# Peeled first and last passes, phase-grouped Vector work per slot, and a last tile loaded, mixed and stored in pieces

A Trainium2 kernel in raw Bass, reviewed for correctness before it was run.

## The reference

~~~python
import numpy as np
import jax
import jax.numpy as jnp
def _softmax(x, axis=-1):
    return jax.nn.softmax(x, axis=axis)
def _gelu(x):
    return jax.nn.gelu(x, approximate=True)
def _silu(x):
    return jax.nn.silu(x)
def _sigmoid(x):
    return jax.nn.sigmoid(x)
def _layernorm(x, axis=-1, eps=1e-5):
    m = jnp.mean(x, axis=axis, keepdims=True)
    v = jnp.var(x, axis=axis, keepdims=True)
    return (x - m) / jnp.sqrt(v + eps)
def _scatter_add(tgt, idx, src, axis=0):
    return tgt.at[idx].add(src)
def _segment_sum(src, seg, n):
    return jax.ops.segment_sum(src, seg, n)
kernel_name = 'mk_rec_standalone_d1_rec_27464e'
def setup_inputs(seed: int = 0):
    np.random.seed(seed)
    _w = jnp.asarray
    def _rec_inputs():
        import jax
        import jax.numpy as jnp
        _rk = jax.random.key(seed)
        r_initial = -0.000125008 + 0.999885 * jax.random.normal(jax.random.fold_in(_rk, 1), (16384, 2048), jnp.float32)
        r_X = -1.52775e-05 + 0.999936 * jax.random.normal(jax.random.fold_in(_rk, 2), (16384, 2048), jnp.float32)
        return r_initial, r_X
    r_initial, r_X = _rec_inputs()
    def _L0_rec_setup():
        import jax, jax.numpy as jnp
        import numpy as np
        B, D = (16384, 2048)
        key = jax.random.key(seed)
        k1, k2, k3 = jax.random.split(key, 3)
        stdv = 1.0 / np.sqrt(D)
        initial = jax.random.normal(k1, (B, D), dtype=jnp.float32)
        X = jax.random.normal(k2, (B, D), dtype=jnp.float32)
        alphas = jax.random.uniform(k3, (D, 1), dtype=jnp.float32, minval=-stdv, maxval=stdv)
        bias = jnp.zeros((D,), dtype=jnp.float32)
        return {'initial': initial, 'X': X, 'alphas': alphas, 'bias': bias}
    _L0_rec_all = _L0_rec_setup()
    _L0_rec_in = {k: v for k, v in _L0_rec_all.items() if k in ('alphas', 'bias', )}
    del _L0_rec_all
    return {
        "r_initial": r_initial,
        "r_X": r_X,
        "L0_rec_alphas": _L0_rec_in["alphas"],
        "L0_rec_bias": _L0_rec_in["bias"],
    }
def reference(r_initial, r_X, L0_rec_alphas, L0_rec_bias):
    import jax
    import jax.numpy as jnp
    def _L0_rec_ref(initial, X, alphas, bias):
        import jax, jax.numpy as jnp
        import numpy as np
        B, D = (16384, 2048)
        scale = X @ alphas
        return initial * scale + X + bias
    y = _L0_rec_ref(r_initial, r_X, L0_rec_alphas, L0_rec_bias)
    return y
_drawn_inputs = setup_inputs
def setup_inputs(seed=0):
    import zlib
    import numpy as np
    out = dict(_drawn_inputs(seed))
    spreads = {'L0_rec_bias': (0.0, 0.1)}
    factors = {}
    for name, (base, spread) in spreads.items():
        noise = np.random.default_rng([zlib.crc32(name.encode()), seed]).standard_normal(out[name].shape)
        drawn = base * np.exp(spread * noise) if base else spread * noise
        out[name] = jnp.asarray(drawn.astype(out[name].dtype))
    for name, factor in factors.items():
        out[name] = (out[name] * factor).astype(out[name].dtype)
    return out
~~~

## The kernel before

This version passed the check below.

~~~python
from contextlib import ExitStack
import concourse.bass as bass
from concourse import mybir
from concourse.alu_op_type import AluOpType as ALU
F32 = mybir.dt.float32
PARTITIONS = 128
ROWS = 2
SLOTS = 4
BANK = 512
DMA_DONE = 16
def rec_scale_program(nc, initial, X, alphas, bias, out):
    B, D = X.shape
    TILE_ROWS = PARTITIONS * ROWS
    TILES = B // TILE_ROWS
    BANKS = D // BANK
    assert B % TILE_ROWS == 0 and D % BANK == 0 and TILES % SLOTS == 0 and 2 * BANKS <= 8
    PASSES = TILES // SLOTS
    with ExitStack() as ctx:
        def sbuf(name, shape):
            return ctx.enter_context(nc.sbuf_tensor(name, shape, F32))
        def sem(name):
            return ctx.enter_context(nc.semaphore(name))
        x_tiles = sbuf("x_tiles", [PARTITIONS, SLOTS, ROWS, D])
        init_tiles = sbuf("init_tiles", [PARTITIONS, SLOTS, ROWS, D])
        products = sbuf("products", [PARTITIONS, D])
        scales = sbuf("scales", [PARTITIONS, SLOTS, ROWS])
        ones = sbuf("ones", [1, PARTITIONS])
        alphas_row = sbuf("alphas_row", [1, D])
        bias_row = sbuf("bias_row", [1, D])
        alphas_all = ctx.enter_context(nc.psum_tensor("alphas_all", [PARTITIONS, D], F32))
        bias_all = ctx.enter_context(nc.psum_tensor("bias_all", [PARTITIONS, D], F32))
        alphas_loaded, bias_loaded = sem("alphas_loaded"), sem("bias_loaded")
        ones_ready = sem("ones_ready")
        alphas_spread, bias_spread = sem("alphas_spread"), sem("bias_spread")
        x_loaded = [sem(f"x_loaded{s}") for s in range(SLOTS)]
        init_loaded = [sem(f"init_loaded{s}") for s in range(SLOTS)]
        stored = [sem(f"stored{s}") for s in range(SLOTS)]
        dots_done = sem("dots_done")
        shifts_done = sem("shifts_done")
        mixes_done = sem("mixes_done")
        def x_dram(row0):
            return X[bass.ds(row0, TILE_ROWS), :].rearrange("(p r) d -> p r d", p=PARTITIONS)
        def init_dram(row0):
            return initial[bass.ds(row0, TILE_ROWS), :].rearrange("(p r) d -> p r d", p=PARTITIONS)
        def out_dram(row0):
            return out[bass.ds(row0, TILE_ROWS), :].rearrange("(p r) d -> p r d", p=PARTITIONS)
        block = ctx.enter_context(nc.Block())
        @block.sync
        def _(sp):
            sp.dma_start(alphas_row[:], alphas.rearrange("d a -> a d")).then_inc(alphas_loaded, DMA_DONE)
            sp.dma_start(bias_row[:], bias.rearrange("(a d) -> a d", a=1)).then_inc(bias_loaded, DMA_DONE)
            for s in range(SLOTS):
                sp.dma_start(x_tiles[:, s], x_dram(s * TILE_ROWS)).then_inc(x_loaded[s], DMA_DONE)
                sp.dma_start(init_tiles[:, s], init_dram(s * TILE_ROWS)).then_inc(init_loaded[s], DMA_DONE)
            with sp.Fori(1, PASSES) as n:
                for s in range(SLOTS):
                    row0 = n * (SLOTS * TILE_ROWS) + s * TILE_ROWS
                    sp.wait_ge(mixes_done, n * (SLOTS * ROWS) + (s + 1 - SLOTS) * ROWS)
                    sp.dma_start(x_tiles[:, s], x_dram(row0)).then_inc(x_loaded[s], DMA_DONE)
                    sp.wait_ge(stored[s], n * DMA_DONE)
                    sp.dma_start(init_tiles[:, s], init_dram(row0)).then_inc(init_loaded[s], DMA_DONE)
        @block.tensor
        def _(pe):
            pe.wait_ge(ones_ready, 1)
            pe.wait_ge(alphas_loaded, DMA_DONE)
            for b in range(BANKS):
                cols = slice(b * BANK, (b + 1) * BANK)
                nc.tensor.matmul(alphas_all[:, cols], ones[:], alphas_row[:, cols],
                                 start=True, stop=True).then_inc(alphas_spread, 1)
            pe.wait_ge(bias_loaded, DMA_DONE)
            for b in range(BANKS):
                cols = slice(b * BANK, (b + 1) * BANK)
                nc.tensor.matmul(bias_all[:, cols], ones[:], bias_row[:, cols],
                                 start=True, stop=True).then_inc(bias_spread, 1)
        @block.vector
        def _(dve):
            nc.vector.memset(ones[:], 1.0).then_inc(ones_ready, 1)
            dve.wait_ge(alphas_spread, BANKS)
            dve.wait_ge(bias_spread, BANKS)
            with dve.Fori(0, PASSES) as n:
                for s in range(SLOTS):
                    dve.wait_ge(x_loaded[s], n * DMA_DONE + DMA_DONE)
                    for r in range(ROWS):
                        done = n * (SLOTS * ROWS) + (s * ROWS + r)
                        nc.vector.tensor_tensor_reduce(
                            out=products[:], in0=x_tiles[:, s, r], in1=alphas_all[:], scale=1.0,
                            scalar=0.0, op0=ALU.mult, op1=ALU.add,
                            accum_out=scales[:, s, r:r + 1]).then_inc(dots_done, 1)
                        nc.vector.tensor_tensor(x_tiles[:, s, r], x_tiles[:, s, r], bias_all[:],
                                                ALU.add).then_inc(shifts_done, 1)
                        if r == 0:
                            dve.wait_ge(init_loaded[s], n * DMA_DONE + DMA_DONE)
                        dve.wait_ge(dots_done, done + 1)
                        dve.wait_ge(shifts_done, done + 1)
                        nc.vector.scalar_tensor_tensor(
                            out=init_tiles[:, s, r], in0=init_tiles[:, s, r],
                            scalar=scales[:, s, r:r + 1], in1=x_tiles[:, s, r],
                            op0=ALU.mult, op1=ALU.add).then_inc(mixes_done, 1)
        @block.scalar
        def _(act):
            with act.Fori(0, PASSES) as n:
                for s in range(SLOTS):
                    act.wait_ge(mixes_done, n * (SLOTS * ROWS) + (s + 1) * ROWS)
                    act.dma_start(out_dram(n * (SLOTS * TILE_ROWS) + s * TILE_ROWS),
                                  init_tiles[:, s]).then_inc(stored[s], DMA_DONE)
            for s in range(SLOTS):
                act.wait_ge(stored[s], PASSES * DMA_DONE)
_INS = ['r_initial', 'r_X', 'L0_rec_alphas', 'L0_rec_bias']
_OUTS = [((16384, 2048), 'float32')]
def kernel(**inputs):
    import numpy as _np
    import concourse.bacc as _bacc
    from concourse import mybir as _mybir
    from concourse.bass_utils import run_bass_kernel_spmd as _run
    nc = _bacc.Bacc("TRN2", target_bir_lowering=False, num_devices=1)
    arrays, args = {}, []
    for name in _INS:
        a = _np.ascontiguousarray(inputs[name])
        arrays[f"in_{name}_dram"] = a
        args.append(nc.dram_tensor(f"in_{name}_dram", a.shape, _mybir.dt.from_np(a.dtype), kind="ExternalInput").ap())
    for i, (shape, dtype) in enumerate(_OUTS):
        dt = _mybir.dt.from_np(_np.dtype(dtype))
        args.append(nc.dram_tensor(f"out_{i}_dram", shape, dt, kind="ExternalOutput").ap())
    rec_scale_program(nc, *args)
    r = _run(nc, [arrays], core_ids=[0])
    got = tuple(r.results[0][f"out_{i}_dram"] for i in range(len(_OUTS)))
    return got[0]
~~~

## The change

The version shortens both ends of the pipeline while keeping the four-slot ring of 256-row tiles in between. The first dot products start as soon as alphas are spread over PSUM, without waiting for the bias. The last tile's `initial` is loaded, mixed and stored in four pieces, so the final loads, Vector work and stores overlap. Within a slot the Vector engine runs both dot products, then both bias additions, then both mixes, so each result has time to land before its reader needs it.

~~~diff
--- before.py
+++ after.py
@@ -6,15 +6,17 @@
 PARTITIONS = 128
 ROWS = 2
 SLOTS = 4
 BANK = 512
+PIECES = 2
 DMA_DONE = 16
 def rec_scale_program(nc, initial, X, alphas, bias, out):
     B, D = X.shape
     TILE_ROWS = PARTITIONS * ROWS
     TILES = B // TILE_ROWS
     BANKS = D // BANK
-    assert B % TILE_ROWS == 0 and D % BANK == 0 and TILES % SLOTS == 0 and 2 * BANKS <= 8
+    assert B % TILE_ROWS == 0 and D % BANK == 0 and D % PIECES == 0 and TILES % SLOTS == 0
+    assert 2 * BANKS <= 8
     PASSES = TILES // SLOTS
     with ExitStack() as ctx:
         def sbuf(name, shape):
             return ctx.enter_context(nc.sbuf_tensor(name, shape, F32))
@@ -33,33 +35,49 @@
         ones_ready = sem("ones_ready")
         alphas_spread, bias_spread = sem("alphas_spread"), sem("bias_spread")
         x_loaded = [sem(f"x_loaded{s}") for s in range(SLOTS)]
         init_loaded = [sem(f"init_loaded{s}") for s in range(SLOTS)]
+        last_init_loaded = [sem(f"last_init_loaded{i}") for i in range(ROWS * PIECES)]
+        last_stored = sem("last_stored")
+        last_mixes_done = sem("last_mixes_done")
         stored = [sem(f"stored{s}") for s in range(SLOTS)]
         dots_done = sem("dots_done")
         shifts_done = sem("shifts_done")
         mixes_done = sem("mixes_done")
-        def x_dram(row0):
-            return X[bass.ds(row0, TILE_ROWS), :].rearrange("(p r) d -> p r d", p=PARTITIONS)
-        def init_dram(row0):
-            return initial[bass.ds(row0, TILE_ROWS), :].rearrange("(p r) d -> p r d", p=PARTITIONS)
-        def out_dram(row0):
-            return out[bass.ds(row0, TILE_ROWS), :].rearrange("(p r) d -> p r d", p=PARTITIONS)
+        def tile_of(dram, row0):
+            return dram[bass.ds(row0, TILE_ROWS), :].rearrange("(p r) d -> p r d", p=PARTITIONS)
+        LAST = SLOTS - 1
+        LAST_ROW0 = (TILES - 1) * TILE_ROWS
+        PIECE = D // PIECES
+        def piece(c):
+            return slice(c * PIECE, (c + 1) * PIECE)
         block = ctx.enter_context(nc.Block())
         @block.sync
         def _(sp):
+            def load_again(n, s):
+                row0 = n * (SLOTS * TILE_ROWS) + s * TILE_ROWS
+                sp.wait_ge(mixes_done, n * (SLOTS * ROWS) + (s + 1 - SLOTS) * ROWS)
+                sp.dma_start(x_tiles[:, s], tile_of(X, row0)).then_inc(x_loaded[s], DMA_DONE)
+                sp.wait_ge(stored[s], n * DMA_DONE)
+                sp.dma_start(init_tiles[:, s], tile_of(initial, row0)).then_inc(init_loaded[s], DMA_DONE)
             sp.dma_start(alphas_row[:], alphas.rearrange("d a -> a d")).then_inc(alphas_loaded, DMA_DONE)
             sp.dma_start(bias_row[:], bias.rearrange("(a d) -> a d", a=1)).then_inc(bias_loaded, DMA_DONE)
             for s in range(SLOTS):
-                sp.dma_start(x_tiles[:, s], x_dram(s * TILE_ROWS)).then_inc(x_loaded[s], DMA_DONE)
-                sp.dma_start(init_tiles[:, s], init_dram(s * TILE_ROWS)).then_inc(init_loaded[s], DMA_DONE)
-            with sp.Fori(1, PASSES) as n:
+                sp.dma_start(x_tiles[:, s], tile_of(X, s * TILE_ROWS)).then_inc(x_loaded[s], DMA_DONE)
+                sp.dma_start(init_tiles[:, s], tile_of(initial, s * TILE_ROWS)).then_inc(init_loaded[s], DMA_DONE)
+            with sp.Fori(1, PASSES - 1) as n:
                 for s in range(SLOTS):
-                    row0 = n * (SLOTS * TILE_ROWS) + s * TILE_ROWS
-                    sp.wait_ge(mixes_done, n * (SLOTS * ROWS) + (s + 1 - SLOTS) * ROWS)
-                    sp.dma_start(x_tiles[:, s], x_dram(row0)).then_inc(x_loaded[s], DMA_DONE)
-                    sp.wait_ge(stored[s], n * DMA_DONE)
-                    sp.dma_start(init_tiles[:, s], init_dram(row0)).then_inc(init_loaded[s], DMA_DONE)
+                    load_again(n, s)
+            for s in range(SLOTS - 1):
+                load_again(PASSES - 1, s)
+            sp.wait_ge(mixes_done, (TILES - SLOTS) * ROWS)
+            sp.dma_start(x_tiles[:, LAST], tile_of(X, LAST_ROW0)).then_inc(x_loaded[LAST], DMA_DONE)
+            sp.wait_ge(stored[LAST], (PASSES - 1) * DMA_DONE)
+            for r in range(ROWS):
+                for c in range(PIECES):
+                    sp.dma_start(init_tiles[:, LAST, r, piece(c)],
+                                 tile_of(initial, LAST_ROW0)[:, r, piece(c)]).then_inc(
+                                     last_init_loaded[r * PIECES + c], DMA_DONE)
         @block.tensor
         def _(pe):
             pe.wait_ge(ones_ready, 1)
             pe.wait_ge(alphas_loaded, DMA_DONE)
@@ -73,39 +91,79 @@
                 nc.tensor.matmul(bias_all[:, cols], ones[:], bias_row[:, cols],
                                  start=True, stop=True).then_inc(bias_spread, 1)
         @block.vector
         def _(dve):
+            def dots(n, s):
+                dve.wait_ge(x_loaded[s], n * DMA_DONE + DMA_DONE)
+                for r in range(ROWS):
+                    nc.vector.tensor_tensor_reduce(
+                        out=products[:], in0=x_tiles[:, s, r], in1=alphas_all[:], scale=1.0,
+                        scalar=0.0, op0=ALU.mult, op1=ALU.add,
+                        accum_out=scales[:, s, r:r + 1]).then_inc(dots_done, 1)
+            def shifts(s):
+                for r in range(ROWS):
+                    nc.vector.tensor_tensor(x_tiles[:, s, r], x_tiles[:, s, r], bias_all[:],
+                                            ALU.add).then_inc(shifts_done, 1)
+            def mixes(n, s):
+                dve.wait_ge(init_loaded[s], n * DMA_DONE + DMA_DONE)
+                for r in range(ROWS):
+                    slices = n * (SLOTS * ROWS) + (s * ROWS + r + 1)
+                    dve.wait_ge(dots_done, slices)
+                    dve.wait_ge(shifts_done, slices)
+                    nc.vector.scalar_tensor_tensor(
+                        out=init_tiles[:, s, r], in0=init_tiles[:, s, r],
+                        scalar=scales[:, s, r:r + 1], in1=x_tiles[:, s, r],
+                        op0=ALU.mult, op1=ALU.add).then_inc(mixes_done, 1)
+            def mix_last():
+                dve.wait_ge(dots_done, TILES * ROWS)
+                dve.wait_ge(shifts_done, TILES * ROWS)
+                for r in range(ROWS):
+                    for c in range(PIECES):
+                        dve.wait_ge(last_init_loaded[r * PIECES + c], DMA_DONE)
+                        nc.vector.scalar_tensor_tensor(
+                            out=init_tiles[:, LAST, r, piece(c)], in0=init_tiles[:, LAST, r, piece(c)],
+                            scalar=scales[:, LAST, r:r + 1], in1=x_tiles[:, LAST, r, piece(c)],
+                            op0=ALU.mult, op1=ALU.add).then_inc(last_mixes_done, 1)
             nc.vector.memset(ones[:], 1.0).then_inc(ones_ready, 1)
             dve.wait_ge(alphas_spread, BANKS)
+            dots(0, 0)
             dve.wait_ge(bias_spread, BANKS)
-            with dve.Fori(0, PASSES) as n:
+            shifts(0)
+            mixes(0, 0)
+            for s in range(1, SLOTS):
+                dots(0, s)
+                shifts(s)
+                mixes(0, s)
+            with dve.Fori(1, PASSES - 1) as n:
                 for s in range(SLOTS):
-                    dve.wait_ge(x_loaded[s], n * DMA_DONE + DMA_DONE)
-                    for r in range(ROWS):
-                        done = n * (SLOTS * ROWS) + (s * ROWS + r)
-                        nc.vector.tensor_tensor_reduce(
-                            out=products[:], in0=x_tiles[:, s, r], in1=alphas_all[:], scale=1.0,
-                            scalar=0.0, op0=ALU.mult, op1=ALU.add,
-                            accum_out=scales[:, s, r:r + 1]).then_inc(dots_done, 1)
-                        nc.vector.tensor_tensor(x_tiles[:, s, r], x_tiles[:, s, r], bias_all[:],
-                                                ALU.add).then_inc(shifts_done, 1)
-                        if r == 0:
-                            dve.wait_ge(init_loaded[s], n * DMA_DONE + DMA_DONE)
-                        dve.wait_ge(dots_done, done + 1)
-                        dve.wait_ge(shifts_done, done + 1)
-                        nc.vector.scalar_tensor_tensor(
-                            out=init_tiles[:, s, r], in0=init_tiles[:, s, r],
-                            scalar=scales[:, s, r:r + 1], in1=x_tiles[:, s, r],
-                            op0=ALU.mult, op1=ALU.add).then_inc(mixes_done, 1)
+                    dots(n, s)
+                    shifts(s)
+                    mixes(n, s)
+            for s in range(SLOTS):
+                dots(PASSES - 1, s)
+                shifts(s)
+                if s < LAST:
+                    mixes(PASSES - 1, s)
+            mix_last()
         @block.scalar
         def _(act):
-            with act.Fori(0, PASSES) as n:
+            def store(n, s):
+                act.wait_ge(mixes_done, n * (SLOTS * ROWS) + (s + 1) * ROWS)
+                act.dma_start(tile_of(out, n * (SLOTS * TILE_ROWS) + s * TILE_ROWS),
+                              init_tiles[:, s]).then_inc(stored[s], DMA_DONE)
+            with act.Fori(0, PASSES - 1) as n:
                 for s in range(SLOTS):
-                    act.wait_ge(mixes_done, n * (SLOTS * ROWS) + (s + 1) * ROWS)
-                    act.dma_start(out_dram(n * (SLOTS * TILE_ROWS) + s * TILE_ROWS),
-                                  init_tiles[:, s]).then_inc(stored[s], DMA_DONE)
+                    store(n, s)
+            for s in range(SLOTS - 1):
+                store(PASSES - 1, s)
+            for r in range(ROWS):
+                for c in range(PIECES):
+                    act.wait_ge(last_mixes_done, r * PIECES + c + 1)
+                    act.dma_start(tile_of(out, LAST_ROW0)[:, r, piece(c)],
+                                  init_tiles[:, LAST, r, piece(c)]).then_inc(last_stored, DMA_DONE)
             for s in range(SLOTS):
-                act.wait_ge(stored[s], PASSES * DMA_DONE)
+                act.wait_ge(stored[s], (PASSES if s < LAST else PASSES - 1) * DMA_DONE)
+            act.wait_ge(last_stored, ROWS * PIECES * DMA_DONE)
 _INS = ['r_initial', 'r_X', 'L0_rec_alphas', 'L0_rec_bias']
 _OUTS = [((16384, 2048), 'float32')]
 def kernel(**inputs):
     import numpy as _np
~~~

## The check

The check is the build for the chip, then a run in the instruction-level simulator with its race detector on. The run must end, and the outputs must be finite and agree with the reference within bounds. The ways it can end:

A. it passes
B. a data race: two accesses to the same memory (SBUF, PSUM or DRAM) that nothing orders, a PSUM bank conflict among them
C. a semaphore race: a wait that different increments can meet, or an increment or clear that is not ordered with a wait and can change what the wait sees
D. deadlock or hang: instructions wait on each other for ever, whether the build finds the cycle, the simulator stops, or the run times out
E. NaN or inf turns up in an output or on the way
F. wrong values: finite, but they differ from the reference by more than the check allows
G. a read of memory that was never written or still holds another tile's data, or an access out of bounds
H. the build refuses the kernel: no space, an operand or instruction that the hardware rules do not allow, or a check of the builder such as low-precision accumulation
I. the chip stops the program with an error

## The review, before the run

The numbers are B = 16384, D = 2048, TILES = 64, PASSES = 16, BANKS = 4, LAST = 3, and two row slices per tile.

**Vector counts.** `dots` and `shifts` run for 4 slots in pass 0, 56 in `Fori(1, PASSES - 1)` and 4 in the last pass. Both counters therefore end at 128, which is what `mix_last` waits for. `mixes_done` receives 8 + 112 + 6 = 126. The last three whole-tile stores wait for 122, 124 and 126. `last_mixes_done` reaches 4, and its waits are 1 to 4.

**SP reloads.** For n = 15 the waits on `mixes_done` are 114, 116 and 118, then `(TILES - SLOTS) * ROWS` = 120. Each is the count after that slot's pass-14 mixes. Those mixes are the last readers of `x_tiles[:, s]`, and they had already waited for the slot's dots and shifts. `stored[LAST]` must reach 240, which the 15 stores from `Fori(0, PASSES - 1)` supply. There is no circular wait: the pass-14 store needs only `mixes_done` at 120, which needs no later load.

**DMA semaphores.** `x_loaded[s]`, `init_loaded[s]` and `stored[s]` still have one transfer in flight each, because the next one is gated by the consumer of the previous one. The four last loads have one semaphore each. The four last stores share `last_stored`, but the only wait is for the full 64, which no subset can meet. The end waits are 256 for slots 0 to 2 and 240 for slot 3, as issued.

**In-order increments.** `mixes` waits for `slices` while both dots and both shifts may be outstanding. Vector is a strict FIFO, so the first increment belongs to r = 0. The earlier version's waits on `mixes_done` relied on the same order.

**PSUM.** `dots(0, 0)` now runs while PE may still be writing `bias_all`. Each tensor is 8 KiB per partition, so `alphas_all` fills four banks and `bias_all` the other four. The Trainium skill's PSUM page makes a collision a matter of the same bank and quadrant, and no bank is shared. `shifts(0)` comes after `dve.wait_ge(bias_spread, BANKS)`.

**Read after write on Vector.** `scales` and the shifted `x_tiles` are read only after the waits on `dots_done` and `shifts_done`. In `mix_last` the two waits for 128 cover all four pieces. Pieces occupy disjoint columns of `init_tiles[:, LAST, r]`, so loading one, mixing another and storing a third do not overlap.

**Write after read on Vector.** The shift overwrites `x_tiles[:, s, r]` after the dot read it, with no wait. The earlier version did the same with adjacent instructions and passed.

**Least trusted place.** `products[:]` is a dump for the elementwise output. Previously `dve.wait_ge(dots_done, done + 1)` stood between any two writes of it. Now the two `tensor_tensor_reduce` calls in `dots` write it back to back, which is an unwaited write after write on one engine. Nothing reads `products`, so the values cannot suffer. The question is only whether the detector demands a semaphore there. The Trainium skill's VectorE page describes stale same-engine reads after writes; two writes from one in-order queue are a different case. Across slots the writes remain separated by the `dots_done` wait in `mixes`. This should be accepted, but the earlier version does not prove it.

**Shapes and bounds.** `LAST_ROW0` = 16128, and 16128 + 256 = 16384. The load and the store use the same `tile_of(...)[:, r, piece(c)]`, so rows and columns agree. Static row offsets through `bass.ds` were already in use. SBUF use is unchanged, and the semaphores number 26.

**Numerics.** Each element goes through the same operations in the same order, with the dot taken before the bias is added to X. Every read buffer is written first.

Chances: A 77%, B 14%, C 3%, D 1%, E 0.5%, F 1.5%, G 1%, H 1.5%, I 0.5%.

Forecast: A

## The result

The version failed with a data race.

~~~text
RaceCondition: Single-core race (core 0)
WRITE(products) without proper synchronization with prior op WRITE(products) which is DVE instruction #2, but this WRITE is only synchronized with DVE instructions through #1.
Prior Instruction I-156 : DVE TENSOR_TENSOR_REDUCE wait:S[x_loaded0]>=16 out=[dt.float32@products_set:[[2048, 128], [1, 2048]], dt.float32@scales_set:[[8, 128], [1, 1]]] in=[dt.float32@x_tiles_set:[[16384, 128], [1, 2048]], dt.float32@alphas_all_set:[[2048, 128], [1, 2048]], 0, 1] isa_opcode=174 verify=True op_name=TENSOR_TENSOR_REDUCE rd1_en=True subdim=0 shape=CustomDveShape.TTSS imm2=0.0 row=1 perf_max=0 stateful=False 
Current Instruction I-157 : DVE TENSOR_TENSOR_REDUCE out=[dt.float32@products_set:[[2048, 128], [1, 2048]], dt.float32@scales_set+1:[[8, 128], [1, 1]]] in=[dt.float32@x_tiles_set+2048:[[16384, 128], [1, 2048]], dt.float32@alphas_all_set:[[2048, 128], [1, 2048]], 0, 1] isa_opcode=174 verify=True op_name=TENSOR_TENSOR_REDUCE rd1_en=True subdim=0 shape=CustomDveShape.TTSS imm2=0.0 row=1 perf_max=0 stateful=False 
~~~

## The repair

A later version passed the same check. Against the failing version:

~~~diff
--- before.py
+++ after.py
@@ -24,7 +24,7 @@
             return ctx.enter_context(nc.semaphore(name))
         x_tiles = sbuf("x_tiles", [PARTITIONS, SLOTS, ROWS, D])
         init_tiles = sbuf("init_tiles", [PARTITIONS, SLOTS, ROWS, D])
-        products = sbuf("products", [PARTITIONS, D])
+        products = sbuf("products", [PARTITIONS, ROWS, D])
         scales = sbuf("scales", [PARTITIONS, SLOTS, ROWS])
         ones = sbuf("ones", [1, PARTITIONS])
         alphas_row = sbuf("alphas_row", [1, D])
@@ -96,7 +96,7 @@
                 dve.wait_ge(x_loaded[s], n * DMA_DONE + DMA_DONE)
                 for r in range(ROWS):
                     nc.vector.tensor_tensor_reduce(
-                        out=products[:], in0=x_tiles[:, s, r], in1=alphas_all[:], scale=1.0,
+                        out=products[:, r], in0=x_tiles[:, s, r], in1=alphas_all[:], scale=1.0,
                         scalar=0.0, op0=ALU.mult, op1=ALU.add,
                         accum_out=scales[:, s, r:r + 1]).then_inc(dots_done, 1)
             def shifts(s):
~~~

## Which parts matter

Each of these was run through the same check:

- only the part of the repair at lines 27 to 27 (from `products = sbuf("products", [PARTITIONS, D])`) of the failing version: was refused by the build ("AssertionError: custom_op TENSOR_TENSOR_REDUCE: free size mismatch: AP[0] has 2048 elements per partition, AP[1] has 4096 elements per partition /   line 182, in kernel: rec_scale_program(nc, *args) /   line 93, in rec_scale_program: @block.vector")
- only the part of the repair at lines 99 to 99 (from `out=products[:], in0=x_tiles[:, s, r], in1=alphas_all[:], scale=1.0,`) of the failing version: was refused by the build ("AssertionError: custom_op TENSOR_TENSOR_REDUCE: free size mismatch: AP[0] has 2048 elements per partition, AP[1] has 1 elements per partition /   line 182, in kernel: rec_scale_program(nc, *args) /   line 93, in rec_scale_program: @block.vector")

## Why

**The fault.** The change groups the Vector work by phase. `dots` runs a loop over r that issues only this:

`nc.vector.tensor_tensor_reduce(out=products[:], in0=x_tiles[:, s, r], in1=alphas_all[:], ...).then_inc(dots_done, 1)`

Both trips write all of `products`, which is one `[PARTITIONS, D]` buffer. Between them there is no wait on `dots_done`.

In the earlier version each dot was followed by a shift, then `dve.wait_ge(dots_done, done + 1)`, then the mix. The next dot therefore came after a wait that proved the previous dot complete. The regrouping moved that wait into `mixes`, after both dots. It still orders one `dots` call against the next, but no longer the two dots inside one call.

**The message.** The first Vector instruction is `nc.vector.memset(ones[:], 1.0)`. The second and third are the r = 0 and r = 1 dots of `dots(0, 0)`. The operands agree: I-156 waits for `x_loaded0` at 16 and reads `x_tiles_set` at offset 0. I-157 reads at offset 2048 and sends its sum to `scales_set+1`.

When I-157 issues, Vector knows that instruction #1 has finished. PE waited for `ones_ready` before its matmuls, and Vector waited for `alphas_spread`. Nothing says that #2 has finished, hence "only synchronized with DVE instructions through #1". The conflict is on `products` alone, because the two accumulator outputs are different columns of `scales`.

Every other call of `dots` has the same pair. The tool stopped at the first.

**The repair.** `products` becomes `[PARTITIONS, ROWS, D]`, and the dot writes `products[:, r]`. The two dots of a call now write disjoint 2048-element rows. Row r is written again only in the next `dots` call. By then `mixes` has waited for `slices` up to the second dot of the slot. The one slot without `mixes` is the last slot of the last pass, and no `dots` call follows it. The shared bytes are gone, so this removes the conflict rather than hiding it. It costs 8 KiB more per partition.

The two lines are one edit. Each alone was refused by the build with a free size mismatch: 2048 against 4096 elements with only the allocation changed, and 2048 against 1 with only the index changed. Those runs show that both are needed, but say nothing separately about the race.

A `dve.wait_ge(dots_done, ...)` between the two dots should also order them, as the earlier version's wait did. That would give up part of the back-to-back issue that the grouping brings (not run).

**What has nothing to do with it.** The peeled passes, the `bias_spread` wait moved behind `dots(0, 0)`, the four-piece last tile, and the semaphores `last_init_loaded`, `last_stored` and `last_mixes_done` are unchanged in the passing version. So is the shift that overwrites `x_tiles[:, s, r]` after the dot has read it with no wait between. The checker accepted that write after read both before the change and after the repair.

**Not settled.** No run shows what value `products` would have held, and no run isolates the detector's rule beyond this pair.

## On a chip

Probably only the checker objects: no line reads `products`, and the sums go to separate columns of `scales`, so any mixture of the two dumps would leave the output unchanged. That rests on the code; the Trainium skill's VectorE page measures stale same-engine reads after writes, not two overlapping writes, and nothing shown tests this pair on a chip.

## The review in hindsight

The review found the exact place and named the mechanism: "Now the two `tensor_tensor_reduce` calls in `dots` write it back to back, which is an unwaited write after write on one engine." It then chose A and gave B 14%.

The step that went wrong is "This should be accepted". The sentence that leads to it, "two writes from one in-order queue are a different case", is right about what was measured, but it gives no ground for acceptance. The forecast let queue order stand for a wait between the two writes, with no passing code as support. The only unwaited pair it could cite from the earlier version was a write after a read, the shift over `x_tiles`, which says nothing about a second write.

The earlier code held the clue, as the review itself noted. Any two writes of `products` there had `dve.wait_ge(dots_done, done + 1)` between them, so its pass gave no evidence for the new pair. The argument that nothing reads `products` bears on output values, not on whether the detector finds two unordered accesses.

Its other closures held: the counts, the reload waits, the PSUM bank split, the shared `last_stored` and the write after read on `x_tiles` are all unchanged in the version that passed.

## What to carry to other kernels

When a loop body is regrouped into phases, list every scratch buffer that successive trips write, dumps that nobody reads included, and check which wait used to separate those writes. In these runs two unwaited Vector writes of the same bytes were reported as a race, and the versions with a wait between them or with separate space passed. The unwaited shift, which itself reads `x_tiles[:, s, r]` and overwrites it in place after the dot has read it, was accepted in these runs, which is the checker's verdict on this pair and not a measurement on a chip. Where several Vector instructions write the same bytes before the next wait, add a wait or an explicit drain, or give each its own copy; for copies, change the allocation and the index together, and check that a wait or an explicit drain still stands before each copy is written again.
